# A change to a kernel

A Trainium2 kernel in raw Bass. Each change is traced through the code before it is run; then its result is given, and at the end why.

## The inputs

From the reference program:

~~~python
kernel_name = 'mk_sandwich_d1_jaxref_r8_4619d5'
~~~

The reference program's inputs, by name, type and shape:

~~~text
L0_attn_x: float32 [2, 1024, 512]
L0_attn_wq_a: float32 [192, 512]
L0_attn_q_norm_w: float32 [192]
L0_attn_wq_b: float32 [6144, 192]
L0_attn_wkv_a: float32 [128, 512]
L0_attn_kv_norm_w: float32 [64]
L0_attn_wkv_b: float32 [8192, 64]
L0_attn_wo: float32 [512, 4096]
L0_ffn_w_gate: int32 [1376, 512]
L0_ffn_w_up: int32 [1376, 512]
L0_ffn_w_down: int32 [512, 1376]
L0_ffn_scale_gate: float32 []
L0_ffn_scale_up: float32 []
L0_ffn_scale_down: float32 []
~~~

## The kernel

This version passes the check below. Parts that the changes do not touch are left out, as marked.

~~~python
import concourse.bass as bass
from concourse import mybir
from contextlib import ExitStack
F32 = mybir.dt.float32
F32R = mybir.dt.float32r
I32 = mybir.dt.int32
ALU = mybir.AluOpType
ACT = mybir.ActivationFunctionType
P = 128
BATCH, SEQ, DM = 2, 1024, 512
TOKENS = BATCH * SEQ
NT = TOKENS // P
JT = SEQ // P
KD = DM // P
NH, NOPE, ROPE, VD = 32, 128, 64, 128
QL, KVL = 192, 64
HALF = ROPE // 2
QB = QL - P
AW = QL + KVL + ROPE
GH = 4
NG = NH // GH
GK = GH * KVL // P
HID = 1376
HT = -(-HID // P)
FG = 2
NFG = -(-HT // FG)
TB = 512
NTB = TOKENS // TB
FH = 4
LAG = 2
Q_STEPS = (1, 3)
O_STEPS = (0, 2)
M_STEP = 5
LN_EPS, RMS_EPS = 1e-5, 1e-6
FAR = 1e38
class Lane:
    def __init__(self, reached, sem=None):
        self.reached, self.sem, self.count, self.steps = reached, sem, 0, []
        self.passed = {}
    def need(self, *names):
        for n in names:
            if n is not None:
                assert n in self.reached, n
                self.steps.append(("need", n))
    def go(self, issue, done=None):
        if done is not None:
            assert done not in self.reached, done
            self.count += 1
            self.reached[done] = (self.sem, self.count)
        self.steps.append(("go", issue, self.sem if done is not None else None, 1))
    def load(self, issue, done, sem):
        assert done not in self.reached, done
        n = sem.count = sem.count + 16
        self.reached[done] = (sem, n)
        self.steps.append(("go", issue, sem, 16))
    def play(self, eng):
        for kind, what, *inc in self.steps:
            if kind == "need":
                sem, value = self.reached[what]
                if self.passed.get(sem.name, 0) < value:
                    self.passed[sem.name] = value
                    eng.wait_ge(sem.handle, value)
            else:
                ins = what(eng)
                if inc[0] is not None:
                    ins.then_inc(inc[0].handle, inc[1])
        self.steps = []
class Sem:
    def __init__(self, ctx, nc, name):
        self.name, self.count = name, 0
        self.handle = ctx.enter_context(nc.semaphore(name))
class Core:
    def __init__(self, ctx, nc):
        self.ctx, self.nc, self.reached, self.sems = ctx, nc, {}, {}
        self.pe, self.act, self.dve, self.pool = (
            Lane(self.reached, Sem(ctx, nc, f"s_{n}")) for n in ("pe", "act", "dve", "pool"))
        self.sync = Lane(self.reached)
    def dma_sem(self, name):
        if name not in self.sems:
            self.sems[name] = Sem(self.ctx, self.nc, f"s_{name}")
        return self.sems[name]
    def play(self):
        with self.nc.Block() as block:
            block.sync(self.sync.play)
            block.tensor(self.pe.play)
            block.vector(self.dve.play)
            block.scalar(self.act.play)
            block.gpsimd(self.pool.play)
def f32(ap):
    return ap.bitcast(F32)
def split_passes(a_high, a_low, b_high, b_low):
    return [(a_high, b_high), (a_high, b_low), (a_low, b_high)]
def mm_chain(eng, out, pairs):
    for n, (stationary, moving) in enumerate(pairs):
        ins = eng.matmul(out, stationary, moving, start=n == 0, stop=n == len(pairs) - 1)
    return ins
def layer_kernel(nc, x, wa, wqn, wqp, wk, wv, wo, qw, kvw, rope_k, rope_q, far, wg, wu, wd,
                 sg, su, sd, out):
    weff_dram = nc.dram_tensor("weff", (NH, P, 4 * P), F32R, kind="Internal").ap()
    m_dram = nc.dram_tensor("m_fold", (NG, P, GK * 2 * DM), F32R, kind="Internal").ap()
    attn_dram = nc.dram_tensor("attn_out", (NT, P, DM), F32, kind="Internal").ap()
    x2_dram = nc.dram_tensor("x_mid", (NT, P, DM), F32, kind="Internal").ap()
    x_t = x.rearrange("(n p) d -> n p d", p=P)
    out_t = out.rearrange("(n p) d -> n p d", p=P)
    with ExitStack() as whole:
        core = Core(whole, nc)
        def sb(ctx, name, shape, dt=F32):
            return ctx.enter_context(nc.sbuf_tensor(name, shape, dt))
        def pb(ctx, name, width=512):
            return ctx.enter_context(nc.psum_tensor(name, [P, width], F32))
# ... lines 111 to 137 left out
def latents(core, ctx, sb, pb, ident, x_t, wa, qw, kvw, rope_k, q_lat, k_high, k_low, lat2):
    pe, act, dve, pool, sync = core.pe, core.act, core.dve, core.pool, core.sync
    NX, NA = 4, 3
# ... lines 141 to 167 left out
    def load_x(i):
        if i >= NX:
            sync.need(("xn", i - NX))
        sync.load(lambda e: e.dma_start(xin[:, i % NX, :], x_t[i]), ("x", i),
                  core.dma_sem(f"x{i % NX}"))
# ... lines 173 to 181 left out
    def split_wa():
        act.need("wa")
        act.go(lambda e: e.activation(wa_high[:, :, :], wa_raw[:, :, :], ACT.Copy), done="wa high")
        dve.need("wa high")
        dve.go(lambda e: e.tensor_tensor(wa_low[:, :, :], wa_raw[:, :, :], f32(wa_high[:, :, :]),
                                         ALU.subtract), done="wa low")
    def statistics(i):
        if i + 1 < NT and i >= 2:
            load_x(i + 1)
        dve.need(("x", i))
        dve.go(lambda e: e.bn_stats(stats[:, i, :], xin[:, i % NX, :]), done=("st", i))
        dve.need(("st", i))
        dve.go(lambda e: e.bn_aggr(mv[:, i, :], stats[:, i, :]), done=("mv", i))
        act.need(("mv", i), "eps1")
        act.go(lambda e: e.activation(dev[:, i:i + 1], mv[:, i, 1:2], ACT.Sqrt,
                                      bias=eps[:, 0:1]), done=("dev", i))
    def normalise(i):
        dve.need(("dev", i))
        dve.go(lambda e: e.reciprocal(rstd[:, i:i + 1], dev[:, i:i + 1]), done=("rstd", i))
        dve.need(("rstd", i))
        if i >= 2:
            dve.need(("T", i - 2))
        dve.go(lambda e: e.tensor_scalar(xn[:, i % 2, :], xin[:, i % NX, :], mv[:, i, 0:1],
                                         rstd[:, i:i + 1], ALU.subtract, ALU.mult),
               done=("xn", i))
    def transpose_x(i):
        r = i % 2
        pe.need(("xn", i), "ident")
        if i >= 2:
            pe.need(("xt low", i - 2))
        def issue(e):
            for k in range(KD):
                ins = e.transpose(t_ps[r][:, k * P:(k + 1) * P], xn[:, r, k * P:(k + 1) * P],
                                  ident[:, :])
            return ins
        pe.go(issue, done=("T", i))
# ... lines 218 to 231 left out
        pairs = []
# ... lines 233 to 279 left out
    def transpose_latents(i):
# ... lines 281 to 284 left out
        if i >= 2:
            pe.need(("k low", i - 2))
        def issue(e):
            e.transpose(u[:, 0:P], qn[:, r, 0:P], ident[:, :])
            e.transpose(u[:, P:2 * P], qn[:, r, P:2 * P], ident[:, :])
            return e.transpose(u[:, 2 * P:3 * P], kk[:, r, :], ident[:, :])
        pe.go(issue, done=("U", i))
# ... lines 292 to 302 left out
        low = q_lat["b_both"][QB:P, tok]
# ... lines 304 to 310 left out
def fold_queries(core, ctx, sb, pb, wqn, wqp, wk, weff_dram):
# ... lines 312 to 317 left out
    def load(s):
        r = s % 2
        heads = slice(s * FH, (s + 1) * FH)
        if s == 0:
            sync.load(lambda e: e.dma_start(wk_sb[:, :, :], wk), "wk", core.dma_sem("wk"))
        if s >= 2:
            sync.need(("fold", s - 2), ("rot", s - 2))
        sync.load(lambda e: e.dma_start(wqn_sb[:, r, :, :], wqn[:, heads, :]),
                  ("wqn", s), core.dma_sem(f"wqn{r}"))
        sync.load(lambda e: e.dma_start(
            wqp_sb[:, r, :, :], wqp[:, :, s * FH * ROPE:(s + 1) * FH * ROPE]),
            ("wqp", s), core.dma_sem(f"wqp{r}"))
    def fold(s):
        r = s % 2
        heads = slice(s * FH, (s + 1) * FH)
        free = ("weff out", s - 2) if s >= 2 else None
        pe.need(("wqn", s), "wk", ("fold low", s - 1) if s else None)
        f = f_ps[:, :].rearrange("p (h c d) -> p h c d", h=FH, c=2)
        def issue(e):
            for h in range(FH):
                for c in range(2):
                    ins = e.matmul(f[:, h, c, :], wqn_sb[:, r, h, c * P:(c + 1) * P],
                                   wk_sb[:, s * FH + h, :], start=True, stop=True)
            return ins
        pe.go(issue, done=("fold", s))
# ... lines 343 to 378 left out
def attention(core, ctx, sb, pb, ident, rope_q, far, q_lat, k_high, k_low, lat2, weff_dram,
              m_dram, wv, wo, attn_dram):
    pe, act, dve, pool, sync = core.pe, core.act, core.dve, core.pool, core.sync
    CW = 512
    PAIR = 2 * P
# ... lines 384 to 397 left out
    rinv = sb(ctx, "rinv", [P, 4])
    NPR = 3
    prob = sb(ctx, "prob", [P, NPR, SEQ])
    pt_high = sb(ctx, "pt_high", [P, 2, JT, PAIR], F32R)
    pt_low = sb(ctx, "pt_low", [P, 2, JT, PAIR], F32R)
# ... lines 403 to 406 left out
    acc = sb(ctx, "acc", [P, JT, DM])
    s_ps = [pb(ctx, f"s_ps{i}", 1024) for i in range(2)]
    p_ps = [pb(ctx, f"p_ps{i}") for i in range(2)]
    x_ps = pb(ctx, "x_ps")
# ... lines 411 to 415 left out
    heads = [(b, h) for b in range(BATCH) for h in range(NH)]
    jobs = [(n, j) for n in range(len(heads)) for j in range(JT)]
    n_groups = len(heads) // GH
    x_read = [None]
    p_turn = [0]
    p_read = [None, None]
    def queries_load(n):
        if n >= 2:
            sync.need(("Q", n - 2, 1))
        sync.load(lambda e: e.dma_start(
            f32(weff[:, n % 2, :, :]).rearrange("p c n -> p (c n)"),
            f32(weff_dram[heads[n][1]])), ("weff", n), core.dma_sem(f"weff{n % 2}"))
    def queries(n, c):
        b, r = heads[n][0], n % 2
        tok = slice(b * SEQ + c * CW, b * SEQ + (c + 1) * CW)
        col = slice(c * CW, (c + 1) * CW)
        w = weff[:, r, :, :]
        pe.need(("weff", n), x_read[0])
        pairs = split_passes(w[:, 0, :], w[:, 1, :], q_lat["a_high"][:, tok],
                             q_lat["a_low"][:, tok])
        pairs += [(w[:, 2, :], q_lat["b_both"][:, tok]),
                  (w[0:QB, 3, :], q_lat["b_both"][0:QB, tok])]
        pe.go(lambda e: mm_chain(e, x_ps[:, :], pairs), done=("Q", n, c))
        before = ("q split", n, 0) if c else ("q split", n - 1, 1) if n else None
        act.need(("Q", n, c), before)
        act.go(lambda e: e.activation(q_raw[:, :], x_ps[:, :], ACT.Copy), done=("q raw", n, c))
        x_read[0] = ("q raw", n, c)
    def queries_turn(n, c):
        col = slice(c * CW, (c + 1) * CW)
        pool.need(("q raw", n, c), "cos_q", "sin_q", pool_last[0])
        pool.go(lambda e: e.tensor_tensor(qf[:, :], q_raw[:, :], cos_q[:, col], ALU.mult),
                done=("q cos", n, c))
        pool.need(("q cos", n, c))
        for to, at in ((KVL, KVL + HALF), (KVL + HALF, KVL)):
            pool.go(lambda e, to=to, at=at: e.tensor_tensor(
                qs[to:to + HALF, :], q_raw[at:at + HALF, :], sin_q[at:at + HALF, col],
                ALU.mult), done=("q sin", n, c, to))
            pool.need(("q sin", n, c, to))
        pool.go(lambda e: e.tensor_tensor(qf[KVL:P, :], qf[KVL:P, :], qs[KVL:P, :],
                                          ALU.add), done=("q turned", n, c))
        pool_last[0] = ("q turned", n, c)
    def queries_split(n, c):
        r = n % 2
        col = slice(c * CW, (c + 1) * CW)
        act.need(("q turned", n, c), ("S", n - 2, JT - 1) if n >= 2 else None)
        act.go(lambda e: e.activation(q_high[:, r, col], qf[:, :], ACT.Copy),
               done=("q high", n, c))
        pool.need(("q high", n, c), pool_last[0])
        pool.go(lambda e: e.tensor_tensor(q_low[:, r, col], qf[:, :],
                                          f32(q_high[:, r, col]), ALU.subtract),
                done=("q split", n, c))
        pool_last[0] = ("q split", n, c)
    pool_last = [None]
    def halves(j):
        width = (j + 1) * P
        return [(c, min(CW, width - c)) for c in range(0, width, CW)]
    def scores(i):
        n, j = jobs[i]
        b, r = heads[n][0], n % 2
        s = s_ps[i % 2]
        q = slice(j * P, (j + 1) * P)
        pe.need(("q split", n, j * P // CW), ("exp", i - 2) if i >= 2 else None)
        def issue(e):
            for c, w in halves(j):
                keys = slice(b * SEQ + c, b * SEQ + c + w)
                ins = mm_chain(e, s[:, c:c + w], split_passes(
                    q_high[:, r, q], q_low[:, r, q], k_high[:, keys], k_low[:, keys]))
            return ins
        pe.go(issue, done=("S", n, j))
        width = (j + 1) * P
        dve.need(("S", n, j), "far")
        dve.go(lambda e: e.tensor_tensor_reduce(
            out=s[:, 0:width], in0=s[:, 0:width], in1=far_sb[:, SEQ - width:SEQ], scale=1.0,
            scalar=3e38, op0=ALU.add, op1=ALU.min, accum_out=nbias[:, i % 4:i % 4 + 1]),
            done=("bias", i))
    def exponential(i):
        n, j = jobs[i]
        width = (j + 1) * P
        k = i % 4
        act.need(("bias", i), ("PT", i - NPR) if i >= NPR else None,
                 ("rinv", i - 4) if i >= 4 else None)
        act.go(lambda e: e.activation(prob[:, i % NPR, 0:width], s_ps[i % 2][:, 0:width],
                                      ACT.Exp, bias=nbias[:, k:k + 1], scale=-1.0,
                                      accum_out=rsum[:, k:k + 1]), done=("exp", i))
    def normalise(i):
        n, j = jobs[i]
        width = (j + 1) * P
        k = i % 4
        p = prob[:, i % NPR, 0:width]
        dve.need(("exp", i), ("norm", i - 4) if i >= 4 else None)
        dve.go(lambda e: e.reciprocal(rinv[:, k:k + 1], rsum[:, k:k + 1]), done=("rinv", i))
        dve.need(("rinv", i))
        dve.go(lambda e: e.tensor_scalar(p, p, rinv[:, k:k + 1], None, ALU.mult),
               done=("norm", i))
    def transpose_probs(i):
        n, j = jobs[i]
        unit, side = i // 2, i % 2
        slot = unit % 2
        for c, w in halves(j):
            bank = p_turn[0] % 2
            p_turn[0] += 1
            pe.need(("norm", i), p_read[bank])
            def issue(e, c=c, w=w, bank=bank):
                for t in range(0, w, P):
                    ins = e.transpose(p_ps[bank][:, t:t + P],
                                      prob[:, i % NPR, c + t:c + t + P], ident[:, :])
                return ins
            last = c + w == (j + 1) * P
            name = ("PT", i) if last else ("PT", i, c)
            pe.go(issue, done=name)
            src = p_ps[bank][:, 0:w].rearrange("p (t s) -> p t s", s=P)
            to = (slice(None), slot, slice(c // P, (c + w) // P), slice(side * P, side * P + P))
            act.need(name, ("PV", unit - 2) if unit >= 2 else None)
            act.go(lambda e, src=src, to=to: e.activation(pt_high[to], src, ACT.Copy),
                   done=("pt high", i, c))
            dve.need(("pt high", i, c))
            dve.go(lambda e, src=src, to=to: e.tensor_tensor(
                pt_low[to], src, f32(pt_high[to]), ALU.subtract), done=("pt low", i, c))
            p_read[bank] = ("pt low", i, c)
    def values(unit):
        n, j = jobs[2 * unit]
        b = heads[n][0]
        slot, at = unit % 2, unit % 2 * PAIR
        pe.need(*[("pt low", i, c) for i in (2 * unit, 2 * unit + 1)
                  for c, _ in halves(jobs[i][1])])
        if unit >= 2 and unit % 2 == 0:
            pe.need(("O", unit // 2 - 1))
        work = [(0, 0, pt_high)]
        work += [(j + 1, P, part) for part in (pt_high, pt_low)]
        work += [(t, 0, part) for t in range(1, j + 1) for part in (pt_high, pt_low)]
        work += [(0, 0, pt_low)]
        def issue(e):
            for m, (t, c, part) in enumerate(work):
                ins = e.matmul(o_ps[:, at + c:at + PAIR], lat2[:, b * JT + t, :],
                               part[:, slot, t, c:PAIR], start=m == 0,
                               stop=m == len(work) - 1)
            return ins
        pe.go(issue, done=("PV", unit))
    def collect(k):
        n, c = k // 2, k % 2
        col = slice(c * CW, (c + 1) * CW)
        mine = slice(0, KVL) if n % 2 == 0 else slice(KVL, P)
        other = slice(KVL, P) if n % 2 == 0 else slice(0, KVL)
        act.need(("PV", 2 * k + 1), ("O", k - 1) if k else None)
        act.go(lambda e: e.activation(o_part[mine, :], o_ps[other, :], ACT.Copy),
               done=("o part", k))
        dve.need(("o part", k), ("ot low", n - 2 + (n + 1) % 2, c) if n >= 2 else None)
        dve.go(lambda e: e.tensor_tensor(o_sum[mine, col], o_ps[mine, :], o_part[mine, :],
                                         ALU.add), done=("O", k))
    def collect_split(k):
        n, c = k // 2, k % 2
        if n % 2 == 0:
            return
        col = slice(c * CW, (c + 1) * CW)
        g, kt = n // GH, n % GH // 2
        act.need(("O", k), ("OP", g - 2, JT - 1) if g >= 2 else None)
        act.go(lambda e: e.activation(ot_high[:, g % 2, kt, col], o_sum[:, col], ACT.Copy),
               done=("ot high", n, c))
        pool.need(("ot high", n, c), pool_last[0])
        pool.go(lambda e: e.tensor_tensor(ot_low[:, g % 2, kt, col], o_sum[:, col],
                                          f32(ot_high[:, g % 2, kt, col]), ALU.subtract),
                done=("ot low", n, c))
        pool_last[0] = ("ot low", n, c)
    def values_weights_load(p):
        if p >= 1:
            sync.need(("M", p - 1))
        sync.load(lambda e: e.dma_start(wv_sb[:, :, :], wv[:, 2 * p:2 * p + 2, :]),
                  ("wv", p), core.dma_sem("wv"))
        sync.load(lambda e: e.dma_start(wo_sb[:, :, :], wo[:, 2 * p:2 * p + 2, :]),
                  ("wo", p), core.dma_sem("wo"))
    def fold_values(p):
        g, kt = p // GK, p % GK
        pe.need(("wv", p), ("wo", p), x_read[0])
        def issue(e):
            for n in range(2):
                ins = e.matmul(x_ps[n * KVL:(n + 1) * KVL, :], wv_sb[:, n, :], wo_sb[:, n, :],
                               start=True, stop=True)
            return ins
        pe.go(issue, done=("M", p))
        act.need(("M", p), ("OP", g - 2, JT - 1) if g >= 2 else None,
                 ("m out", g - 2) if g >= 2 else None)
        act.go(lambda e: e.activation(m_in[:, g % 2, kt, 0, :], x_ps[:, :], ACT.Copy),
               done=("m high", p))
        dve.need(("m high", p))
        dve.go(lambda e: e.tensor_tensor(m_in[:, g % 2, kt, 1, :], x_ps[:, :],
                                         f32(m_in[:, g % 2, kt, 0, :]), ALU.subtract),
               done=("m low", p))
        x_read[0] = ("m low", p)
        if kt == GK - 1:
            core.reached["m", g] = core.reached["m low", p]
            sync.need(("m low", p))
            sync.load(lambda e: e.dma_start(
                f32(m_dram[g]), f32(m_in[:, g % 2, :, :, :]).rearrange("p k c n -> p (k c n)")),
                ("m out", g), core.dma_sem(f"m_out{g % 2}"))
    def output_load(g):
        sync.need(("OP", g - 2, JT - 1), ("m out", g - 2) if g < NG + 2 else None,
                  ("m out", g % NG))
        sync.load(lambda e: e.dma_start(
            f32(m_in[:, g % 2, :, :, :]).rearrange("p k c n -> p (k c n)"),
            f32(m_dram[g % NG])), ("m", g), core.dma_sem(f"m_in{g % 2}"))
    def output_project(g, j):
        tile = slice(j * P, (j + 1) * P)
        r, last = g % 2, g * GH + GH - 1
        pe.need(("ot low", last, j * P // CW), ("m", g), x_read[0])
        pairs = []
        for k in range(GK):
            pairs += split_passes(ot_high[:, r, k, tile], ot_low[:, r, k, tile],
                                  m_in[:, r, k, 0, :], m_in[:, r, k, 1, :])
        pe.go(lambda e: mm_chain(e, x_ps[:, :], pairs), done=("OP", g, j))
        if g % NG == 0:
            act.need(("OP", g, j), ("attn out", g // NG - 1, j) if g else None)
            act.go(lambda e: e.activation(acc[:, j, :], x_ps[:, :], ACT.Copy),
                   done=("sum", g, j))
        else:
            dve.need(("OP", g, j), ("sum", g - 1, j))
            dve.go(lambda e: e.tensor_tensor(acc[:, j, :], x_ps[:, :], acc[:, j, :],
                                             ALU.add), done=("sum", g, j))
        x_read[0] = ("sum", g, j)
        if g % NG == NG - 1:
            b = g // NG
            sync.need(("sum", g, j))
            sync.load(lambda e: e.dma_start(attn_dram[b * JT + j], acc[:, j, :]),
                      ("attn out", b, j), core.dma_sem(f"attn{j}"))
    queries_load(0)
    queries_load(1)
    values_weights_load(0)
    for c in range(2):
        queries(0, c)
        queries_turn(0, c)
        queries_split(0, c)
    group_jobs = GH * JT
    output_at = {JT * (j // 2 + 1) + O_STEPS[j % 2]: j for j in range(JT)}
    for i in range(len(jobs) + max(output_at) + 1):
        n, j = jobs[i] if i < len(jobs) else (None, None)
        if n is not None:
            scores(i)
        if 0 <= i - 1 < len(jobs):
            normalise(i - 1)
        if 0 <= i - LAG < len(jobs):
            transpose_probs(i - LAG)
        if n is not None:
            exponential(i)
            if n + 1 < len(heads):
                for c in range(2):
                    if j == Q_STEPS[c]:
                        queries(n + 1, c)
                        queries_turn(n + 1, c)
                    if j == Q_STEPS[c] + 2:
                        queries_split(n + 1, c)
                if j == Q_STEPS[1] + 1 and n + 2 < len(heads):
                    queries_load(n + 2)
        done = i - LAG - 1
        if 0 <= done < len(jobs) and done % 2 == 1:
            values(done // 2)
            if done % 4 == 3:
                collect(done // 4)
        if done >= 4 and done % 4 == 0 and done - 1 < len(jobs):
            collect_split(done // 4 - 1)
        for g in (i // group_jobs - 1, i // group_jobs - 2):
            k = i - (g + 1) * group_jobs
            if 0 <= g < n_groups and k in output_at:
                output_project(g, output_at[k])
                if output_at[k] == JT - 1 and NG <= g + 2 < n_groups:
                    output_load(g + 2)
        if n is not None:
            b, h = heads[n]
            if b == 0 and j == M_STEP and h % GH >= GH - GK:
                p = h // GH * GK + h % GH - (GH - GK)
                fold_values(p)
                if p + 1 < NH // 2:
                    values_weights_load(p + 1)
    for j in range(JT):
        for b in range(BATCH):
            sync.need(("attn out", b, j))
def feed_forward(core, ctx, sb, pb, ident, x_t, x2_dram, attn_dram, wg, wu, wd, sg, su, sd,
                 out_t):
    pe, act, dve, pool, sync = core.pe, core.act, core.dve, core.pool, core.sync
    TT = TB // P
# ... lines 694 to 697 left out
    w_low = sb(ctx, "w_low", [P, 2, 3, KD * FG * P], F32R)
    scale = sb(ctx, "scale", [P, 3])
    acc = sb(ctx, "f_acc", [P, NT, DM])
    xin = sb(ctx, "f_xin", [P, TT, DM])
    tmp = sb(ctx, "f_tmp", [P, 2, DM])
    stats = sb(ctx, "f_stats", [P, 3, NT, 6])
# ... lines 704 to 706 left out
    gate = sb(ctx, "gate", [P, 2, TB])
    mid = sb(ctx, "mid", [P, 2, TB])
    mid_high = sb(ctx, "mid_high", [P, 2, FG, TB], F32R)
    mid_low = sb(ctx, "mid_low", [P, 2, FG, TB], F32R)
# ... lines 711 to 715 left out
    dve.go(lambda e: e.memset(eps[:, :], LN_EPS), done="eps2")
    def hidden(g):
        return g * FG * P, min(FG * P, HID - g * FG * P)
    def weight_views(t, g, n):
        h0, hw = hidden(g)
        if n < 2:
            return t[:, 0:KD * hw].rearrange("p (k h) -> p k h", k=KD)
        return t[:, 0:FG * DM].rearrange("p (k m) -> p k m", k=FG)
    def weight_parts(g, n):
        h0, hw = hidden(g)
        if n < 2:
            return [(P, slice(0, KD * hw))]
        return [(min(P, hw - k * P), slice(k * DM, (k + 1) * DM)) for k in range(-(-hw // P))]
    def weights_load(g):
        h0, hw = hidden(g)
        for n, w in enumerate((wg, wu, wd)):
            if g >= 1:
                sync.need(("w low", g - 1, n))
            dst = weight_views(raw[:, n, :], g, n)
            if n < 2:
                src = w[:, h0:h0 + hw].rearrange("(k p) h -> p k h", p=P)
                sync.load(lambda e, dst=dst, src=src: e.dma_start(dst, src), ("w", g, n, 0),
                          core.dma_sem(f"w_raw{n}"))
            else:
                for k, (rows, _) in enumerate(weight_parts(g, n)):
                    src = w[h0 + k * P:h0 + k * P + rows, :]
                    sync.load(lambda e, dst=dst, src=src, k=k, rows=rows: e.dma_start(
                        dst[0:rows, k, :], src), ("w", g, n, k), core.dma_sem(f"w_raw{n}{k}"))
    def weights_split(g, n):
        r = g % 2
        parts = weight_parts(g, n)
        for k, (rows, s) in enumerate(parts):
            act.need(("w", g, n, k), ("scale", n), ("D", g - 2, NTB - 1) if g >= 2 else None)
            act.go(lambda e, rows=rows, s=s: e.activation(
                w_high[0:rows, r, n, s], raw[0:rows, n, s], ACT.Copy,
                scale=scale[0:rows, n:n + 1]), done=("w high", g, n, k))
            dve.need(("w high", g, n, k))
            dve.go(lambda e, rows=rows, s=s: e.scalar_tensor_tensor(
                out=w_low[0:rows, r, n, s], in0=raw[0:rows, n, s],
                scalar=scale[0:rows, n:n + 1], in1=f32(w_high[0:rows, r, n, s]),
                op0=ALU.mult, op1=ALU.subtract),
                done=("w low", g, n) if k == len(parts) - 1 else None)
    def statistics(which, tiles, ready):
        for i in tiles:
            dve.need(ready(i))
            dve.go(lambda e, i=i: e.bn_stats(stats[:, which, i, :], acc[:, i, :]),
                   done=("fst", which, i))
        for i in tiles:
            dve.need(("fst", which, i))
            dve.go(lambda e, i=i: e.bn_aggr(mv[:, which, i, :], stats[:, which, i, :]),
                   done=("fmv", which, i))
        t = slice(tiles[0], tiles[-1] + 1)
        act.need(("fmv", which, tiles[-1]), "eps2")
        act.go(lambda e: e.activation(dev[:, which, t], mv[:, which, t, 1], ACT.Sqrt,
                                      bias=eps[:, :]), done=("fdev", which, tiles[0]))
    def inverse(which, tiles):
        t = slice(tiles[0], tiles[-1] + 1)
        dve.need(("fdev", which, tiles[0]))
        dve.go(lambda e: e.reciprocal(rstd[:, which, t], dev[:, which, t]),
               done=("frstd", which, tiles[0]))
        dve.need(("frstd", which, tiles[0]))
    def apply_norm(which, i, dst, done):
        dve.go(lambda e: e.tensor_scalar(dst, acc[:, i, :], mv[:, which, i, 0:1],
                                         rstd[:, which, i:i + 1], ALU.subtract, ALU.mult),
               done=done)
    def block(tb):
        return range(tb * TT, (tb + 1) * TT)
    def prepare_load(tb):
        for i in block(tb):
            sync.load(lambda e, i=i: e.dma_start(acc[:, i, :], attn_dram[i]), ("fa", i),
                      core.dma_sem(f"fa{i % TT}"))
            sync.need(("x2", i - TT) if i >= TT else None)
            sync.load(lambda e, i=i: e.dma_start(xin[:, i % TT, :], x_t[i]), ("fx", i),
                      core.dma_sem(f"fx{i % TT}"))
    def prepare_residual(tb):
        inverse(0, block(tb))
        for i in block(tb):
            apply_norm(0, i, acc[:, i, :], ("n0", i))
        for i in block(tb):
            dve.need(("n0", i), ("fx", i))
            dve.go(lambda e, i=i: e.tensor_tensor(acc[:, i, :], acc[:, i, :],
                                                  xin[:, i % TT, :], ALU.add),
                   done=("x2", i))
            sync.need(("x2", i))
            sync.load(lambda e, i=i: e.dma_start(x2_dram[i], acc[:, i, :]), ("x2 out", i),
                      core.dma_sem(f"x2o{i % TT}"))
        statistics(1, block(tb), lambda i: ("x2", i))
    def prepare_transpose(tb):
        inverse(1, block(tb))
        for i in block(tb):
            r = i % 2
            dve.need(("FT", i - 2) if i >= 2 else None)
            apply_norm(1, i, tmp[:, r, :], ("xf", i))
            pe.need(("xf", i), ("ft low", i - 2) if i >= 2 else None)
            def issue(e, i=i, r=r):
                for k in range(KD):
                    ins = e.transpose(t_ps[r][:, k * P:(k + 1) * P],
                                      tmp[:, r, k * P:(k + 1) * P], ident[:, :])
                return ins
            pe.go(issue, done=("FT", i))
            tok = slice(i * P, (i + 1) * P)
            view = t_ps[r][:, :].rearrange("p (k t) -> p k t", k=KD)
            act.need(("FT", i))
            act.go(lambda e, tok=tok, view=view: e.activation(xt_high[:, :, tok], view,
                                                              ACT.Copy), done=("ft high", i))
            dve.need(("ft high", i))
            dve.go(lambda e, tok=tok, view=view: e.tensor_tensor(
                xt_low[:, :, tok], view, f32(xt_high[:, :, tok]), ALU.subtract),
                done=("ft low", i))
    unit = [0]
    unit_of = {}
    def gate_up(g, tb, k):
        h0, hw = hidden(g)
        r, m = g % 2, (g * NTB + tb) % 2
        tok = slice(tb * TB, (tb + 1) * TB)
        rows = min(P, hw - k * P)
        n = unit[0]
        unit[0] += 1
        b = n % 2
        pe.need(("ft low", (tb + 1) * TT - 1), ("w low", g, 0), ("w low", g, 1),
                ("mid", n - 2) if n >= 2 else None)
        for which, bank in ((0, g_ps[b]), (1, u_ps[b])):
            wh = weight_views(w_high[:, r, which, :], g, which)
            wl = weight_views(w_low[:, r, which, :], g, which)
            cols = slice(k * P, k * P + rows)
            pairs = []
            for d in range(KD):
                pairs += split_passes(wh[:, d, cols], wl[:, d, cols], xt_high[:, d, tok],
                                      xt_low[:, d, tok])
            pe.go(lambda e, bank=bank, pairs=pairs: mm_chain(e, bank[0:rows, :], pairs),
                  done=("gu", n, which))
        act.need(("gu", n, 0), ("mid", n - 2) if n >= 2 else None)
        act.go(lambda e: e.activation(gate[0:rows, b, :], g_ps[b][0:rows, :], ACT.Silu),
               done=("silu", n))
        dve.need(("silu", n), ("gu", n, 1), ("mid low", n - 2) if n >= 2 else None)
        dve.go(lambda e: e.tensor_tensor(mid[0:rows, b, :], u_ps[b][0:rows, :],
                                         gate[0:rows, b, :], ALU.mult), done=("mid", n))
        before = g * NTB + tb - 2
        act.need(("mid", n), ("D", before // NTB, before % NTB) if before >= 0 else None)
        act.go(lambda e: e.activation(mid_high[0:rows, m, k, :], mid[0:rows, b, :],
                                      ACT.Copy), done=("mid high", n))
        pool.need(("mid high", n))
        pool.go(lambda e: e.tensor_tensor(mid_low[0:rows, m, k, :], mid[0:rows, b, :],
                                          f32(mid_high[0:rows, m, k, :]), ALU.subtract),
                done=("mid low", n))
        unit_of[g, tb] = n
    down_turn = [0]
    d_read = [None, None]
    def down(g, tb, t):
        h0, hw = hidden(g)
        r, m = g % 2, (g * NTB + tb) % 2
        wh = weight_views(w_high[:, r, 2, :], g, 2)
        wl = weight_views(w_low[:, r, 2, :], g, 2)
        i = tb * TT + t
        b = down_turn[0] % 2
        down_turn[0] += 1
        pe.need(("mid low", unit_of[g, tb]), ("w low", g, 2), d_read[b])
        pairs = []
        for k in range(-(-hw // P)):
            rows = min(P, hw - k * P)
            s = slice(t * P, (t + 1) * P)
            pairs += split_passes(mid_high[0:rows, m, k, s], mid_low[0:rows, m, k, s],
                                  wh[0:rows, k, :], wl[0:rows, k, :])
        name = ("D", g, tb) if t == TT - 1 else ("D", g, tb, t)
        pe.go(lambda e: mm_chain(e, d_ps[b][:, :], pairs), done=name)
        if g == 0:
            act.need(name, ("x2 out", i), ("xf", i))
            act.go(lambda e: e.activation(acc[:, i, :], d_ps[b][:, :], ACT.Copy),
                   done=("part", g, i))
        else:
            dve.need(name, ("part", g - 1, i))
            dve.go(lambda e: e.tensor_tensor(acc[:, i, :], d_ps[b][:, :], acc[:, i, :],
                                             ALU.add), done=("part", g, i))
        d_read[b] = ("part", g, i)
    def finish_load(tb):
        for i in block(tb):
            sync.need(("y", i - TT) if i >= TT else ("x2", NT - TT + i))
            sync.load(lambda e, i=i: e.dma_start(xin[:, i % TT, :], x2_dram[i]), ("fx2", i),
                      core.dma_sem(f"fx{i % TT}"))
    def finish(tiles):
        inverse(2, tiles)
        for i in tiles:
            apply_norm(2, i, acc[:, i, :], ("n2", i))
        for i in tiles:
            dve.need(("n2", i), ("fx2", i))
            dve.go(lambda e, i=i: e.tensor_tensor(acc[:, i, :], acc[:, i, :],
                                                  xin[:, i % TT, :], ALU.add),
                   done=("y", i))
            sync.need(("y", i))
            sync.load(lambda e, i=i: e.dma_start(out_t[i], acc[:, i, :]), ("out", i),
                      core.dma_sem(f"out{i}"))
    prepare_load(0)
    for n, s in enumerate((sg, su, sd)):
        sync.load(lambda e, n=n, s=s: e.dma_start(scale[:, n:n + 1], s.to_broadcast((P, 1))),
                  ("scale", n), core.dma_sem(f"scale{n}"))
    weights_load(0)
    statistics(0, block(0), lambda i: ("fa", i))
    prepare_residual(0)
    weights_split(0, 0)
    prepare_transpose(0)
    weights_split(0, 1)
    blocks = [(g, tb) for g in range(NFG) for tb in range(NTB)]
    last = NFG - 1
    for n in range(len(blocks) + 1):
        g, tb = blocks[n] if n < len(blocks) else (None, None)
        ahead = g == 0 and tb + 1 < NTB
        if g is not None:
            tiles_of = -(-hidden(g)[1] // P)
            if ahead:
                prepare_load(tb + 1)
                statistics(0, block(tb + 1), lambda i: ("fa", i))
            if tb == 1 and g + 1 < NFG:
                weights_load(g + 1)
            for k in range(tiles_of):
                gate_up(g, tb, k)
                if ahead and k == 0:
                    prepare_residual(tb + 1)
            if ahead:
                prepare_transpose(tb + 1)
            if (g, tb) == (0, 0):
                weights_split(0, 2)
            if tb >= 1 and g + 1 < NFG:
                weights_split(g + 1, tb - 1)
            if g == last and tb == 0:
                finish_load(0)
        if n >= 1:
            g, tb = blocks[n - 1]
            for t in range(TT):
                down(g, tb, t)
                if g == last and tb == NTB - 1:
                    i = tb * TT + t
                    statistics(2, range(i, i + 1), lambda i: ("part", last, i))
                    if t >= 1:
                        finish(range(i - 1, i))
            if g == last and tb < NTB - 1:
                statistics(2, block(tb), lambda i: ("part", last, i))
                finish(block(tb))
                finish_load(tb + 1)
    finish(range(NT - 1, NT))
    for i in range(NT):
        sync.need(("out", i), ("x2 out", i))
def _tables():
    import numpy as np
    exponents = np.arange(0, ROPE, 2, dtype=np.float32) / np.float32(ROPE)
    freqs = np.float32(1.0) / np.power(np.float32(10000.0), exponents)
    angles = np.outer(np.arange(SEQ, dtype=np.float32), freqs.astype(np.float32))
    cos, sin = np.cos(angles), np.sin(angles)
    rope_k = np.concatenate([cos, cos, -sin, sin], axis=1).astype(np.float32)
    scale = -1.0 / np.sqrt(np.float64(NOPE + ROPE))
    rope_q = np.zeros((2, P, SEQ), np.float32)
    rope_q[0, 0:KVL] = scale
    rope_q[0, KVL:P] = np.concatenate([cos.T, cos.T]) * scale
    rope_q[1, KVL:P] = np.concatenate([sin.T, -sin.T]) * scale
    far = np.zeros((P, SEQ), np.float32)
    far[:, SEQ - P:] = np.where(np.arange(P)[None, :] > np.arange(P)[:, None], FAR, 0.0)
    return rope_k, rope_q, far
def kernel(**inputs):
# ... lines 973 to 1001 left out
    args = [nc.dram_tensor(n, a.shape, mybir.dt.from_np(a.dtype), kind="ExternalInput").ap()
            for n, a in arrays.items()]
    out = nc.dram_tensor("out", (TOKENS, DM), F32, kind="ExternalOutput").ap()
# ... lines 1005 to 1008 left out
~~~

## The check

Each version is built for the chip and then run in the instruction-level simulator with its race detector on. The run must end, and the outputs must be finite and agree with the reference within bounds. A version can fail by a data race, a semaphore race, a deadlock, NaN or inf, wrong values, a read of memory that it has not written, or a refusal by the build. The simulator fills memory that was never written with NaN and refuses most reads of bytes that still belong to an earlier tile.

## Change 1, to the kernel above

~~~diff
--- before.py
+++ after.py
@@ -28,8 +28,11 @@
 NTB = TOKENS // TB
 FH = 4
 LAG = 2
-Q_STEPS = (1, 3)
-O_STEPS = (0, 2)
+Q_STEPS = (2,6)
+Q_SPLIT = 3
+O_STEPS = (5,7)
+NORM_EARLY = ()
+NORM_ACT = ()
 M_STEP = 5
 LN_EPS, RMS_EPS = 1e-5, 1e-6
 FAR = 1e38
@@ -504,9 +507,14 @@
         p = prob[:, i % NPR, 0:width]
         dve.need(("exp", i), ("norm", i - 4) if i >= 4 else None)
         dve.go(lambda e: e.reciprocal(rinv[:, k:k + 1], rsum[:, k:k + 1]), done=("rinv", i))
-        dve.need(("rinv", i))
-        dve.go(lambda e: e.tensor_scalar(p, p, rinv[:, k:k + 1], None, ALU.mult),
-               done=("norm", i))
+        if j in NORM_ACT:
+            act.need(("rinv", i))
+            act.go(lambda e: e.activation(p, p, ACT.Copy, scale=rinv[:, k:k + 1]),
+                   done=("norm", i))
+        else:
+            dve.need(("rinv", i))
+            dve.go(lambda e: e.tensor_scalar(p, p, rinv[:, k:k + 1], None, ALU.mult),
+                   done=("norm", i))
     def transpose_probs(i):
         n, j = jobs[i]
         unit, side = i // 2, i % 2
@@ -532,7 +540,7 @@
             dve.go(lambda e, src=src, to=to: e.tensor_tensor(
                 pt_low[to], src, f32(pt_high[to]), ALU.subtract), done=("pt low", i, c))
             p_read[bank] = ("pt low", i, c)
-    def values(unit):
+    def values(unit, part):
         n, j = jobs[2 * unit]
         b = heads[n][0]
         slot, at = unit % 2, unit % 2 * PAIR
@@ -541,16 +549,19 @@
         if unit >= 2 and unit % 2 == 0:
             pe.need(("O", unit // 2 - 1))
         work = [(0, 0, pt_high)]
-        work += [(j + 1, P, part) for part in (pt_high, pt_low)]
-        work += [(t, 0, part) for t in range(1, j + 1) for part in (pt_high, pt_low)]
+        work += [(j + 1, P, probs) for probs in (pt_high, pt_low)]
+        work += [(t, 0, probs) for t in range(1, j + 1) for probs in (pt_high, pt_low)]
         work += [(0, 0, pt_low)]
+        cut = len(work) // 2
+        mine = range(cut) if part == 0 else range(cut, len(work))
         def issue(e):
-            for m, (t, c, part) in enumerate(work):
+            for m in mine:
+                t, c, probs = work[m]
                 ins = e.matmul(o_ps[:, at + c:at + PAIR], lat2[:, b * JT + t, :],
-                               part[:, slot, t, c:PAIR], start=m == 0,
+                               probs[:, slot, t, c:PAIR], start=m == 0,
                                stop=m == len(work) - 1)
             return ins
-        pe.go(issue, done=("PV", unit))
+        pe.go(issue, done=("PV", unit) if part else None)
     def collect(k):
         n, c = k // 2, k % 2
         col = slice(c * CW, (c + 1) * CW)
@@ -613,22 +624,32 @@
         sync.load(lambda e: e.dma_start(
             f32(m_in[:, g % 2, :, :, :]).rearrange("p k c n -> p (k c n)"),
             f32(m_dram[g % NG])), ("m", g), core.dma_sem(f"m_in{g % 2}"))
-    def output_project(g, j):
+    tail_turn = [0]
+    def output_project(g, j, tail):
         tile = slice(j * P, (j + 1) * P)
         r, last = g % 2, g * GH + GH - 1
-        pe.need(("ot low", last, j * P // CW), ("m", g), x_read[0])
+        bank, free = x_ps[:, :], x_read[0]
+        if tail:
+            turn = tail_turn[0] % 3
+            tail_turn[0] += 1
+            if turn:
+                bank = s_ps[turn - 1][:, 0:CW]
+                free = ("sum", g, j - 3) if tail_turn[0] > 3 else ("exp", len(jobs) - 1)
+            else:
+                free = ("sum", g, j - 3) if tail_turn[0] > 3 else free
+        pe.need(("ot low", last, j * P // CW), ("m", g), free)
         pairs = []
         for k in range(GK):
             pairs += split_passes(ot_high[:, r, k, tile], ot_low[:, r, k, tile],
                                   m_in[:, r, k, 0, :], m_in[:, r, k, 1, :])
-        pe.go(lambda e: mm_chain(e, x_ps[:, :], pairs), done=("OP", g, j))
+        pe.go(lambda e: mm_chain(e, bank, pairs), done=("OP", g, j))
         if g % NG == 0:
             act.need(("OP", g, j), ("attn out", g // NG - 1, j) if g else None)
-            act.go(lambda e: e.activation(acc[:, j, :], x_ps[:, :], ACT.Copy),
+            act.go(lambda e: e.activation(acc[:, j, :], bank, ACT.Copy),
                    done=("sum", g, j))
         else:
             dve.need(("OP", g, j), ("sum", g - 1, j))
-            dve.go(lambda e: e.tensor_tensor(acc[:, j, :], x_ps[:, :], acc[:, j, :],
+            dve.go(lambda e: e.tensor_tensor(acc[:, j, :], bank, acc[:, j, :],
                                              ALU.add), done=("sum", g, j))
         x_read[0] = ("sum", g, j)
         if g % NG == NG - 1:
@@ -644,37 +665,46 @@
         queries_turn(0, c)
         queries_split(0, c)
     group_jobs = GH * JT
-    output_at = {JT * (j // 2 + 1) + O_STEPS[j % 2]: j for j in range(JT)}
-    for i in range(len(jobs) + max(output_at) + 1):
+    spread = {JT * (j // 2 + 1) + O_STEPS[j % 2]: j for j in range(JT)}
+    end = {LAG + 4 + j: j for j in range(JT)}
+    for i in range(len(jobs) + max(end) + 1):
         n, j = jobs[i] if i < len(jobs) else (None, None)
+        before = 0 <= i - 1 < len(jobs)
+        early = before and jobs[i - 1][1] in NORM_EARLY
+        if early:
+            normalise(i - 1)
         if n is not None:
             scores(i)
-        if 0 <= i - 1 < len(jobs):
+        if before and not early:
             normalise(i - 1)
         if 0 <= i - LAG < len(jobs):
             transpose_probs(i - LAG)
         if n is not None:
             exponential(i)
-            if n + 1 < len(heads):
-                for c in range(2):
-                    if j == Q_STEPS[c]:
-                        queries(n + 1, c)
-                        queries_turn(n + 1, c)
-                    if j == Q_STEPS[c] + 2:
-                        queries_split(n + 1, c)
-                if j == Q_STEPS[1] + 1 and n + 2 < len(heads):
-                    queries_load(n + 2)
+        for c in range(2):
+            at = i - Q_STEPS[c]
+            m = at // JT + 1
+            if at >= 0 and at % JT == 0 and m < len(heads):
+                queries(m, c)
+                queries_turn(m, c)
+                if c == 1 and m + 1 < len(heads):
+                    queries_load(m + 1)
+            at -= Q_SPLIT
+            m = at // JT + 1
+            if at >= 0 and at % JT == 0 and m < len(heads):
+                queries_split(m, c)
         done = i - LAG - 1
-        if 0 <= done < len(jobs) and done % 2 == 1:
-            values(done // 2)
-            if done % 4 == 3:
-                collect(done // 4)
-        if done >= 4 and done % 4 == 0 and done - 1 < len(jobs):
+        if 1 <= done <= len(jobs):
+            values((done - 1) // 2, (done - 1) % 2)
+            if done % 4 == 0:
+                collect(done // 4 - 1)
+        if 5 <= done <= len(jobs) + 1 and done % 4 == 1:
             collect_split(done // 4 - 1)
         for g in (i // group_jobs - 1, i // group_jobs - 2):
             k = i - (g + 1) * group_jobs
+            output_at = end if g == n_groups - 1 else spread
             if 0 <= g < n_groups and k in output_at:
-                output_project(g, output_at[k])
+                output_project(g, output_at[k], tail=g == n_groups - 1)
                 if output_at[k] == JT - 1 and NG <= g + 2 < n_groups:
                     output_load(g + 2)
         if n is not None:
@@ -826,7 +856,7 @@
     unit_of = {}
     def gate_up(g, tb, k):
         h0, hw = hidden(g)
-        r, m = g % 2, (g * NTB + tb) % 2
+        r, m = g % 2, blocks.index((g, tb)) % 2
         tok = slice(tb * TB, (tb + 1) * TB)
         rows = min(P, hw - k * P)
         n = unit[0]
@@ -850,8 +880,8 @@
         dve.need(("silu", n), ("gu", n, 1), ("mid low", n - 2) if n >= 2 else None)
         dve.go(lambda e: e.tensor_tensor(mid[0:rows, b, :], u_ps[b][0:rows, :],
                                          gate[0:rows, b, :], ALU.mult), done=("mid", n))
-        before = g * NTB + tb - 2
-        act.need(("mid", n), ("D", before // NTB, before % NTB) if before >= 0 else None)
+        at = blocks.index((g, tb))
+        act.need(("mid", n), ("D", *blocks[at - 2]) if at >= 2 else None)
         act.go(lambda e: e.activation(mid_high[0:rows, m, k, :], mid[0:rows, b, :],
                                       ACT.Copy), done=("mid high", n))
         pool.need(("mid high", n))
@@ -863,7 +893,7 @@
     d_read = [None, None]
     def down(g, tb, t):
         h0, hw = hidden(g)
-        r, m = g % 2, (g * NTB + tb) % 2
+        r, m = g % 2, blocks.index((g, tb)) % 2
         wh = weight_views(w_high[:, r, 2, :], g, 2)
         wl = weight_views(w_low[:, r, 2, :], g, 2)
         i = tb * TT + t
@@ -904,6 +934,9 @@
             sync.need(("y", i))
             sync.load(lambda e, i=i: e.dma_start(out_t[i], acc[:, i, :]), ("out", i),
                       core.dma_sem(f"out{i}"))
+    blocks = [(g, tb) for pair in range(0, NFG, 2) for tb in range(NTB)
+              for g in range(pair, min(pair + 2, NFG))]
+    last = NFG - 1
     prepare_load(0)
     for n, s in enumerate((sg, su, sd)):
         sync.load(lambda e, n=n, s=s: e.dma_start(scale[:, n:n + 1], s.to_broadcast((P, 1))),
@@ -914,43 +947,49 @@
     weights_split(0, 0)
     prepare_transpose(0)
     weights_split(0, 1)
-    blocks = [(g, tb) for g in range(NFG) for tb in range(NTB)]
-    last = NFG - 1
     for n in range(len(blocks) + 1):
         g, tb = blocks[n] if n < len(blocks) else (None, None)
-        ahead = g == 0 and tb + 1 < NTB
         if g is not None:
-            tiles_of = -(-hidden(g)[1] // P)
-            if ahead:
+            ahead = g < 2 and tb + 1 < NTB
+            if g == 0 and ahead:
                 prepare_load(tb + 1)
-                statistics(0, block(tb + 1), lambda i: ("fa", i))
-            if tb == 1 and g + 1 < NFG:
-                weights_load(g + 1)
-            for k in range(tiles_of):
-                gate_up(g, tb, k)
-                if ahead and k == 0:
-                    prepare_residual(tb + 1)
-            if ahead:
-                prepare_transpose(tb + 1)
             if (g, tb) == (0, 0):
                 weights_split(0, 2)
-            if tb >= 1 and g + 1 < NFG:
-                weights_split(g + 1, tb - 1)
+                weights_load(1)
+            if g == 0 and ahead and tb > 0:
+                statistics(0, block(tb + 1), lambda i: ("fa", i))
+            for k in range(-(-hidden(g)[1] // P)):
+                gate_up(g, tb, k)
+                if (g, tb) == (0, 0):
+                    weights_split(1, k)
+            if (g, tb) == (0, 0):
+                weights_split(1, 2)
+                weights_load(2)
+                statistics(0, block(1), lambda i: ("fa", i))
+            if g == 0 and ahead:
+                prepare_residual(tb + 1)
+            if g == 1 and ahead:
+                prepare_transpose(tb + 1)
             if g == last and tb == 0:
                 finish_load(0)
         if n >= 1:
-            g, tb = blocks[n - 1]
+            g0, tb0 = blocks[n - 1]
             for t in range(TT):
-                down(g, tb, t)
-                if g == last and tb == NTB - 1:
-                    i = tb * TT + t
+                down(g0, tb0, t)
+                if g0 == last and tb0 == NTB - 1:
+                    i = tb0 * TT + t
                     statistics(2, range(i, i + 1), lambda i: ("part", last, i))
                     if t >= 1:
                         finish(range(i - 1, i))
-            if g == last and tb < NTB - 1:
-                statistics(2, block(tb), lambda i: ("part", last, i))
-                finish(block(tb))
-                finish_load(tb + 1)
+            if g0 == last and tb0 < NTB - 1:
+                statistics(2, block(tb0), lambda i: ("part", last, i))
+                finish(block(tb0))
+                finish_load(tb0 + 1)
+            if tb0 == NTB - 1 and g0 + 2 < NFG:
+                for w in range(3):
+                    weights_split(g0 + 2, w)
+                if g0 + 3 < NFG:
+                    weights_load(g0 + 3)
     finish(range(NT - 1, NT))
     for i in range(NT):
         sync.need(("out", i), ("x2 out", i))
~~~

### Trace

1. Hunks in order.
- Constants: `Q_STEPS = (2,6)`, `Q_SPLIT = 3`, `O_STEPS = (5,7)`, empty `NORM_EARLY` and `NORM_ACT`.
- `normalise`: optional scalar-engine scaling of `prob`.
- `values`: one chain into `o_ps` is cut into two issues; only part 1 names ("PV", unit).
- `output_project`: a `tail` mode rotates over `x_ps`, `s_ps[0]`, `s_ps[1]` with a new `free` name.
- Main attention loop: new steps for queries, splits, values, collect, collect_split; `end` schedule for the last group.
- `gate_up` and `down`: `mid_high`/`mid_low` slot and D wait by position in `blocks`.
- Feed-forward loop: groups run in pairs; the weight loads and splits move.

2. `normalise`. `NORM_ACT` is empty, so `j in NORM_ACT` is false for every j and the vector path stays. `early` is also always false, so `normalise(i - 1)` still follows `scores(i)`. No access changes.

3. Queries: does each name exist before it is needed, and is `q_raw` reused safely? For head 1: `queries(1,0)` at i=2, split at i=5; `queries(1,1)` at i=6, split at i=9. `scores(8)` needs ("q split",1,0), named at 5; `scores(12)` needs ("q split",1,1), named at 9. `queries(2,0)` at i=10 makes the scalar engine need ("q split",1,1), from i=9. `queries_load(2)` at i=6 needs ("Q",0,1), from the start. Last: m=63 at i=498 and 502, split at 501 and 505; i=506 gives m=64, refused by `m < len(heads)`. `q_high` slot n%2 waits for ("S", n-2, 7): head 2's split at i=13 against S(0,7) at i=7. Closed.

4. `values`: is `o_ps` accumulation broken by the cut? done=i-3. Unit u runs part 0 at i=2u+4 and part 1 at i=2u+5. For j=0, `work` has 4 entries, cut=2. Part 0 carries start, part 1 carries stop. No other matmul writes `o_ps` between, since the next unit's part 0 is issued later on the same queue. The Trainium skill's PSUM page says a first matmul clears bits over the bank, not data, and that matmuls write in issue order, so unit 1's start leaves unit 0's finished sums. Slot reuse: job 2u+4 is transposed at i=2u+6 and needs ("PV",u), named at 2u+5. `collect(0)` at done=4 follows unit 1 part 1; unit 2 at done=5 needs ("O",0), named. Middle trip, unit 100: i=204 and 205, job 204 transposed at 206. Last: unit 255 at done 511 and 512. These hold.

5. collect_split: split k at done=4k+5. Last k=127 at done=513, i=516, inside the bound. Group g's ("ot low",4g+3,0) comes at i=32g+32 and (…,1) at 32g+36. Spread outputs use offsets 13, 15, 21, 23, 29, 31, 37, 39 from 32(g+1), all later. `end` uses offsets 6 to 13; j=4 is at 10, after 4. The slot wait ("OP",g,7) is named at 32g+71, ahead of group g+2's first split at 32g+80. Folding for group g starts at 32g+21, after OP(g-2,7) at 32g+7. Names exist.

6. The tail with group 14 still open: which order results? n_groups is 16. Group 14 runs at 480+offset: j=6 at i=517, j=7 at i=519. Group 15 runs at 512+6+j: j=0 at 518, j=1 at 519, j=2 at 520, j=3 at 521. At i=519 the loop `for g in (i // group_jobs - 1, i // group_jobs - 2)` visits 15 before 14. The tensor queue is therefore OP(14,6), OP(15,0), OP(15,1), OP(14,7), OP(15,2), OP(15,3).

7. Banks and waits for that sequence.
- OP(15,0): turn 0, `x_ps`, free = `x_read[0]` = ("sum",14,6).
- OP(15,1): turn 1, `s_ps[0]`, free = ("exp",511). Then `x_read[0] = ("sum",15,1)`.
- OP(14,7): not tail, `x_ps`, free = ("sum",15,1). Vector increments count in order, so this also covers sum(15,0), the real reader of `x_ps`.
- OP(15,2): turn 2, `s_ps[1]`, free = ("exp",511). The last exponential has read `s_ps[1]`.
- OP(15,3): turn 0, `x_ps`, `tail_turn[0]` is 4, so free = ("sum",15,0).

Question: who read `x_ps` last before OP(15,3)? The vector engine's sum(14,7): `dve.go(lambda e: e.tensor_tensor(acc[:, j, :], bank, acc[:, j, :], ALU.add)` with bank = `x_ps`. On the vector lane its count is after sum(15,1), hence above sum(15,0).

8. Does another wait order it? OP(15,3)'s other needs are ("ot low",63,0), a pool count, and ("m",15), a load issued after OP(13,7). Neither follows sum(14,7). The wait for sum(15,0) is even dropped by `self.passed`, since sum(15,1) was already waited on for OP(14,7). From OP(14,7) on, the tensor engine issues only OP(15,2) before OP(15,3): scores end at 511, transposes at i=513, values at i=515. So no tensor wait reaches sum(14,7). OP(15,3) overwrites `x_ps`, all 128 partitions and 512 columns, with the vector read unordered against it. The PSUM page also names a matmul write beside a vector read of one bank as a collision.

9. Remaining tail: OP(15,4) takes `s_ps[0]` after sum(15,1), OP(15,5) `s_ps[1]` after sum(15,2), OP(15,6) `x_ps` after sum(15,3), whose count follows sum(14,7). Only the j=3 turn lacks a wait.

10. Feed-forward. NFG=6; blocks run (0,0),(1,0),(0,1),(1,1) and so on. Splits 0 and 1 finish in n=0, where `weights_load(1)` and `weights_load(2)` each follow the preceding w low names. Split 2 at n=7 follows down(0,3) and waits ("D",0,3); gate_up(2,0) at n=8 finds w low 2. Last: split 5 at n=16, gate_up(5,0) at n=17. `prepare_transpose(tb+1)` at n=2tb+1 precedes gate_up(0,tb+1). Position 2 waits D of `blocks[0]`, named at n=1; the parity of position serves both writer and reader. `finish_load(0)` at n=17 follows the sync wait on w low 4, which follows D(2,3), hence every x2 out. Nothing here fails.

11. Weighing. No missing name was found, so the build should finish, and no circular wait was found either. The one fault is the `x_ps` reuse by OP(15,3) without a wait for sum(14,7), missing on every schedule. Wrong values would need the overwrite to win in time; the absent order itself is enough for the race detector. The forecast is a data race on `x_ps` late in attention.

Verdict before the run: it fails with a data race (chance of passing: 4 in 100).

### Result

The version failed with a data race.

~~~text
PsumBankConflict: PSUM bank conflict (core 0): DVE READ(x_ps) and the earlier PE WRITE(x_ps) both use PSUM bank 6, partitions 0-31, and nothing orders them: the earlier instruction is PE instruction #8952 and engine DVE is only synchronized with PE instructions through #8940.
Prior Instruction I-12256 :  PE Matmult out=[dt.float32@x_ps_set:[[512, 128], [1, 512]]] in=[dt.float32r@m_in_set+3072:[[4096, 128], [1, 512]], dt.float32r@ot_low_set+3456:[[4096, 128], [1, 128]]] start_tensor_calc=False stop_tensor_calc=True tile_size=(128, 128) tile_position=(0, 0)  update:S[s_pe]++1
Current Instruction I-17314 : DVE TensorTensor wait:S[s_pe]>=1858 out=[dt.float32@acc_set+3584:[[4096, 128], [1, 512]]] in=[dt.float32@x_ps_set:[[512, 128], [1, 512]], dt.float32@acc_set+3584:[[4096, 128], [1, 512]]] op=AluOpType.add  update:S[s_dve]++1
~~~

## Trying a fix

Steps 7 and 8 found this. PE #8952 (`m_in` +3072, `ot_low` +3456) ends OP(15,3); DVE's read (`acc` +3584) is sum(14,7), synchronized only through #8940, OP(14,7)'s end, two six-matmul chains earlier. `x_ps` needs its own last-reader record, untouched by `s_ps` turns.

~~~diff
--- before.py
+++ after.py
@@ -636,6 +636,4 @@
                 bank = s_ps[turn - 1][:, 0:CW]
                 free = ("sum", g, j - 3) if tail_turn[0] > 3 else ("exp", len(jobs) - 1)
-            else:
-                free = ("sum", g, j - 3) if tail_turn[0] > 3 else free
         pe.need(("ot low", last, j * P // CW), ("m", g), free)
         pairs = []
@@ -652,5 +650,6 @@
             dve.go(lambda e: e.tensor_tensor(acc[:, j, :], bank, acc[:, j, :],
                                              ALU.add), done=("sum", g, j))
-        x_read[0] = ("sum", g, j)
+        if not tail or not turn:
+            x_read[0] = ("sum", g, j)
         if g % NG == NG - 1:
             b = g // NG
~~~

OP(14,7) now waits for sum(15,0), OP(15,3) for sum(14,7), and OP(15,6) for sum(15,3): each the last reader of `x_ps`. The `s_ps` turns keep their own names, with sums 15,1 and 15,2 guarding reuse. All names exist before use, no storage is added, and no circular wait appears. The remaining risk is a second fault hidden behind this one, perhaps in the reordered feed-forward, where none was found. Chance of passing: 90 in 100.

The patched version passed the check.

The pass confirms that the patched version runs race-free and within bounds in the simulator; it was not run on a chip. The patch cures the fault. `x_read[0]` now names only readers of `x_ps`, so OP(14,7) waits for sum(15,0) instead of sum(15,1), and the three-bank rotation stays. The forecast leaves out one reuse: OP(15,7) takes `s_ps[0]` again and waits for sum(15,4).

## Why change 1 failed

The rule: a bank's next writer must be ordered after its last reader, by its own wait or by one that covers it, whichever group that reader belongs to. Before the change every projection used `x_ps` and waited for `x_read[0]`, its last reader.

A chip could be harmed, depending on timing. The Trainium skill's PSUM page says that colliding reads mostly return wrong data, with an error, and a late read would find overwritten sums.

The trace in hindsight. The forecast of the verdict was right. Steps 6 to 8 decided it and hold: the interleaving of groups 14 and 15 at i = 519, then the search for any wait reaching sum(14,7). The failing run settles the doubt about another wait, since DVE and PE were unordered there. It does not test the feed-forward reading of step 10, but the patched version keeps those lines and passed. Step 9's finding that no other tail turn is unprotected is consistent with that pass.

To carry over. When a chain starts rotating over several PSUM banks while an older user of one of them is still being issued, list the merged issue order and check that each writer is ordered after the last reader of that bank, directly or through a wait that covers it, whichever group it belongs to.
